# A change to a kernel

A Trainium2 kernel in raw Bass. Each change is traced through the code before it is run; then its result is given, and at the end why.

## The inputs

The reference program's inputs, by name, type and shape:

~~~text
L0_attn_input_states: float32 [4, 256, 256]
L0_attn_in_proj_w: float32 [10304, 256]
L0_attn_conv_w: float32 [6144, 1, 4]
L0_attn_conv_b: float32 [6144]
L0_attn_dt_bias: float32 [64]
L0_attn_A_log: float32 [64]
L0_attn_D: float32 [64]
L0_attn_norm_w: float32 [4096]
L0_attn_out_proj_w: float32 [256, 4096]
L0_ffn_Wr: float32 [32, 256]
L0_ffn_U: float32 [32, 256, 16]
L0_ffn_V: float32 [32, 16, 256]
L0_ffn_attr: float32 [32, 32]
L0_ffn_Wa: float32 [1, 32]
L1_attn_Wq: float32 [256, 256]
L1_attn_bq: float32 [256]
L1_attn_Wk: float32 [256, 256]
L1_attn_bk: float32 [256]
L1_attn_Wv: float32 [256, 256]
L1_attn_bv: float32 [256]
L1_attn_Wo: float32 [256, 256]
L1_attn_bo: float32 [256]
L1_ffn_w_gate: float32 [256, 1024]
L1_ffn_w_up: float32 [256, 1024]
L1_ffn_w_down: float32 [1024, 256]
~~~

## The kernel

This version passes the check below. Parts that the changes do not touch are left out, as marked.

~~~python
from contextlib import ExitStack
import concourse.bass as bass
from concourse import mybir
F32 = mybir.dt.float32
BF16 = mybir.dt.bfloat16
F16 = mybir.dt.float16
U32 = mybir.dt.uint32
ALU = mybir.AluOpType
ACT = mybir.ActivationFunctionType
AX = mybir.AxisListType
P = 128
TOK, BATCH, SEQ, EMB = 1024, 4, 256, 256
TT = TOK // P
KE = EMB // P
HALF = TOK // 2
HT = HALF // P
# ... lines 17 to 22 left out
EXPERTS, RANK = 32, 16
AH, AD = 16, 16
# ... lines 25 to 27 left out
X_SCALE, W_SCALE = 2048.0, 64.0
UNSCALE = 1.0 / (X_SCALE * W_SCALE)
def build(nc, t_in, out):
    ctx = ExitStack()
    with ctx:
        def sb(name, shape, dt=F32):
            return ctx.enter_context(nc.sbuf_tensor(name, shape, dt))
        def sem(name):
            return ctx.enter_context(nc.semaphore(name))
        bank = [ctx.enter_context(nc.psum_tensor(f"bank{i}", [P, 512], F32)) for i in range(8)]
        ident = sb("ident", [P, P])
# ... lines 39 to 47 left out
        expert_no = sb("expert_no", [P, EXPERTS])
# ... lines 49 to 54 left out
        dtr16 = sb("dtr16", [P, 2, KE, HEADS + EXPERTS], F16)
        w_a = sb("w_a", [P, EXPERTS])
        wqk16 = sb("wqk16", [P, 2, 2, KE, 4 * P], F16)
        wv16 = sb("wv16", [P, 2, KE, EMB], F16)
        wo = sb("wo", [P, 4, EMB])
# ... lines 60 to 62 left out
        bv = sb("bv_sb", [P, EMB])
        bo = sb("bo_sb", [P, EMB])
        x = sb("x_sb", [P, TT, EMB])
        xn = sb("xn", [P, TT, EMB])
        x16 = [sb(n, [P, KE, TOK], F16) for n in ("xh", "xl")]
        gff = sb("gff", [P, TT, EMB])
        s0 = sb("s0", [P, TT, EMB])
        s1 = sb("s1", [P, TT, EMB])
# ... lines 71 to 75 left out
        ssq = sb("ssq", [P, 2, HALF])
# ... lines 77 to 80 left out
        wring = sb("wring", [P, 4, 2, KE, P])
        wt16 = sb("wt16", [P, 2, 2, 2, KE, P], F16)
# ... lines 83 to 88 left out
        at = [0]
        def carve(n):
            at[0] += n
            return area[:, at[0] - n:at[0]]
        bt = [carve(TOK) for _ in range(2)]
        ct = [carve(TOK) for _ in range(2)]
        cv = [carve(HALF) for _ in range(2)]
        hs = carve(HALF)
        hT = [carve(HALF).rearrange("p (t c) -> p t c", t=HT) for _ in range(2)]
        sg = [carve(HALF) for _ in range(2)]
        yg = [carve(HALF) for _ in range(2)]
        sq = [carve(HALF) for _ in range(2)]
        r1 = carve(HALF).rearrange("p (t h i) -> p t h i", t=HT, h=4)
        e1 = carve(HALF).rearrange("p (t h i) -> p t h i", t=HT, h=4)
        e2 = carve(HALF).rearrange("p (t h i) -> p t h i", t=HT, h=4)
        ms = carve(HALF).rearrange("p (t h i) -> p t h i", t=HT, h=4)
        mc = carve(HALF).rearrange("p (t h i) -> p t h i", t=HT, h=4)
        early = at[0]
# ... lines 107 to 127 stand in the diff
        vb = carve(1024).rearrange("p (k h d) -> p k h d", k=2, h=AH)
        pr = [carve(512).rearrange("p (q k) -> p q k", q=2) for _ in range(2)]
        pn = [carve(512).rearrange("p (q k) -> p q k", q=2) for _ in range(2)]
        pT = [carve(512).rearrange("p (k q) -> p k q", k=2) for _ in range(2)]
        oT = carve(1024).rearrange("p (n q) -> p n q", n=4)
        nmx = carve(32).rearrange("p (h q) -> p h q", h=AH)
        den = carve(32).rearrange("p (q h) -> p q h", q=2)
        rden = carve(32).rearrange("p (q h) -> p q h", q=2)
        sgu = [carve(512) for _ in range(2)]
        wgu16 = carve(4096).bitcast(F16).rearrange("p (s a k m g c) -> p s a k m g c", s=2, a=2, k=KE, m=4, g=2)
        hm = s0[:, :, :].rearrange("p t e -> p (t e)").rearrange("p (m t) -> p m t", m=4)
        ha = dd[:, :, :].rearrange("p h i -> p (h i)").rearrange("p (m t) -> p m t", m=4)
        hk = gc[:, :, :, :].rearrange("p t g i -> p (t g i)").rearrange("p (m t) -> p m t", m=4)
        g1 = [carve(512) for _ in range(2)]
        cmpb = carve(1536).bitcast(BF16).rearrange("p (n t) -> p n t", n=6)
        wins = carve(1024).bitcast(BF16).rearrange("p (n t) -> p n t", n=4)
        assert at[0] <= AREA
# ... lines 145 to 150 left out
        aw = sb("aw", [P, EXPERTS])
# ... lines 152 to 159 left out
        pool_const = sem("pool_const")
# ... lines 161 to 163 left out
        xT_done = sem("xT_done")
# ... lines 165 to 168 left out
        sc_done = sem("sc_done")
        route_exp = sem("route_exp")
        hu_done = sem("hu_done")
        hug_ready = sem("hug_ready")
        huT_done = sem("huT_done")
        huT_ready = sem("huT_ready")
        moe_done = sem("moe_done")
        gff_ready = sem("gff_ready")
# ... lines 177 to 208 left out
        early16 = sem("early16")
        attn16 = sem("attn16")
        attn_hi = sem("attn_hi")
        cmp_done = sem("cmp_done")
        wins_ready = sem("wins_ready")
# ... lines 214 to 222 left out
        pT_done = sem("pT_done")
        pT_ready = sem("pT_ready")
        pv_done = sem("pv_done")
        pn_ready = sem("pn_ready")
# ... lines 227 to 233 stand in the diff
        hk_ready = sem("hk_ready")
        g1_ready = sem("g1_ready")
        y_ready = sem("y_ready")
        y_out = sem("y_out")
        chain = sem("chain")
        conv_step = sem("conv_step")
        rden_ready = sem("rden_ready")
        ff_step = sem("ff_step")
# ... lines 242 to 249 left out
        def _(sp_):
            sp_.dma_start(x[:, 0:HT, :], x_dram[:, 0:HT, :]).then_inc(x_in, 16)
            sp_.dma_start(x[:, HT:TT, :], x_dram[:, HT:TT, :]).then_inc(x_in, 16)
            for dst, name in ((ident, "ident"), (later, "later"), (chunk, "chunk"), (upto, "upto"), (diag, "diag"),
# ... lines 254 to 260 left out
            sp_.dma_start(dtr[:, :, HEADS:HEADS + EXPERTS], t_in["w_router"].rearrange("(k p) s -> p k s", p=P)).then_inc(const_in, 16)
            sp_.dma_start(w_a[:, :], t_in["w_a"].partition_broadcast(P)).then_inc(moe_in, 16)
            sp_.dma_start(attr.rearrange("p a b -> p (a b)"), t_in["attr"].partition_broadcast(P)).then_inc(moe_in, 16)
            sp_.dma_start(w_u.rearrange("p (k s) -> p k s", k=KE), t_in["w_u"].rearrange("(k p) s -> p k s", p=P)).then_inc(moe_in, 16)
            sp_.dma_start(w_v, t_in["w_v"].rearrange("(k p) e -> p k e", p=P)).then_inc(moe_in, 16)
            base = 2 * INTER
            for g in range(GROUPS):
# ... lines 268 to 272 left out
                if g == 3:
                    sp_.dma_start(w_out, t_in["w_out"].rearrange("(c p) e -> p c e", p=P)).then_inc(wout_in, 16)
                    sp_.dma_start(wv, t_in["wv"].rearrange("(k p) e -> p k e", p=P)).then_inc(wv_in, 16)
# ... lines 276 to 282 left out
            sp_.dma_start(big[:, 0:2048].rearrange("p (k c) -> p k c", k=KE),
                          t_in["w_gate"].rearrange("(k p) c -> p k c", p=P)).then_inc(ff_in, 16)
            sp_.dma_start(big[:, 2048:4096].rearrange("p (k c) -> p k c", k=KE),
# ... lines 286 to 288 left out
            for h in range(2):
                sp_.wait_ge(y_ready, 2 * h + 2)
                sp_.dma_start(out_dram[:, h * HT:(h + 1) * HT, :], s1[:, h * HT:(h + 1) * HT, :]).then_inc(y_out, 16)
            sp_.wait_ge(y_out, 32)
        @block.gpsimd
        def _(pool):
# ... lines 295 to 301 stand in the diff
            pool.memset(ssq[:, :, :], 0.0).then_inc(ssq_done, 1)
            pool.memset(mb[:, :, :, :, :], 0.0).then_inc(pool_const, 1)
            def hi_part(raw_slot, slot, landed):
                pool.wait_ge(w_in[raw_slot], landed)
                pool.tensor_tensor(wt16[:, slot, 0, :, :, :].rearrange("p a k c -> p (a k c)"),
                                   wring[:, raw_slot, :, :, :].rearrange("p a k c -> p (a k c)"),
                                   w_scale[:, :].broadcast_to([P, 2 * KE * P]), ALU.mult)\
                    .then_inc(wh_ready, 1)
            pool.wait_ge(pool_const, 3)
            hi_part(0, 0, 32)
            hi_part(1, 1, 32)
# ... lines 313 to 318 stand in the diff
                    pool.dma_start(wqk[:, i, k, :, 0:AD], t_in[name][k * P:(k + 1) * P, :].rearrange("p (h d) -> p h d", h=AH))\
                        .then_inc(attn_in, 16)
            for b, name in ((bq, "bq"), (bk, "bk")):
                for r in range(4):
# ... lines 323 to 329 left out
            pool.tensor_tensor(wqk16[:, 0, :, :, :].rearrange("p w k c -> p (w k c)"), wqk.rearrange("p w k h d -> p (w k h d)"),
                               w_scale[:, :].broadcast_to([P, 2 * KE * 4 * P]), ALU.mult).then_inc(attn_hi, 1)
            pool.wait_ge(wv_in, 16)
            pool.tensor_tensor(wv16[:, 0, :, :], wv, w_scale[:, :, None].broadcast_to([P, KE, EMB]), ALU.mult).then_inc(attn_hi, 1)
            for w in range(2, GROUPS + 2):
                pool.wait_ge(bcp_done, 4 * (w - 1))
                hi_part(w % 4, w % 2, 32 * (w // 4 + 1))
                if w >= GROUPS - 2:
                    pool.wait_ge(wout_in, 16)
                    c = slice((w - GROUPS + 2) * (CT // 4), (w - GROUPS + 3) * (CT // 4))
                    pool.tensor_tensor(w_out[:, c, :], w_out[:, c, :], norm_w[:, c, None].broadcast_to([P, CT // 4, EMB]), ALU.mult)\
                        .then_inc(pool_const, 1)
# ... lines 342 to 350 left out
            def m_last(half, p, n):
# ... lines 352 to 357 left out
                pool.tensor_tensor(mc, ms, d[:, None, :, :].broadcast_to([P, HT, 4, CS]), ALU.add).then_inc(m_ready, 1)
            def add_square(half, n, s):
                pool.wait_ge(sq_ready, n + 1)
                pool.wait_ge(ssq_done, n + 1)
                pool.tensor_tensor(ssq[:, half, :], ssq[:, half, :], sq[s % 2], ALU.add).then_inc(ssq_done, 1)
# ... lines 363 to 389 left out
            for half in range(2):
                body(half, 0, False)
                with pool.Fori(1, NJ - 1) as j:
                    body(half, j, False)
# ... lines 394 to 424 stand in the diff
            act.activation(sd[:, :], mv[:, :, 1], ACT.Sqrt, bias=eps_ln[:, :]).then_inc(act_step, 1)
            act.wait_ge(xT_done, 1)
            for i in range(4):
                act.activation(x16[0][:, i // 2, (i % 2) * HALF:(i % 2 + 1) * HALF], bank[i][:, :], ACT.Copy, scale=X_SCALE)\
# ... lines 429 to 432 left out
            act.activation(sp[1], sp[1], ACT.Exp, scale=-1.0).then_inc(act_step, 1)
# ... lines 434 to 436 left out
            act.activation(decay[:, :, :], sp[2], ACT.Ln).then_inc(act_step, 1)
            act.wait_ge(suffix_done, 1)
            act.activation(decay[:, :, :], bank[5][:, :], ACT.Exp).then_inc(decay_ready, 1)
# ... lines 440 to 453 stand in the diff
                    act.wait_ge(bc_silu, 4 * g + u - 1)
                tile = INTER // P + (u // 2) * GROUPS + g
                act.activation(cv[u % 2], bank[u][:, :], ACT.Identity, scale=conv_w[:, tile, TAPS - 1:TAPS],
                               bias=conv_b[:, tile:tile + 1]).then_inc(bc_tap, 1)
            def bc_silu_of(g, u):
                act.wait_ge(bc_conv, 4 * g + u + 1)
                dst = (bt, ct)[u // 2][g % 2]
                act.activation(dst[:, (u % 2) * HALF:(u % 2 + 1) * HALF], cv[u % 2], ACT.Silu).then_inc(bc_silu, 1)
            def g_blocks(g):
                act.wait_ge(g_done, g + 1)
                for i in range(2):
                    src = bank[4 + i][:, :].rearrange("p (t c) -> p t c", t=HT)
                    for q in range(4):
                        last = act.activation(gc[32 * q:32 * q + 32, i * HT:(i + 1) * HT, g, :],
                                              src[32 * q:32 * q + 32, :, 32 * q:32 * q + 32], ACT.Copy)
                last.then_inc(g_ready, 1)
            for g in range(GROUPS + 1):
                for u in range(4):
                    if g < GROUPS:
# ... lines 473 to 480 stand in the diff
                act.activation(cv[0], bank[0][:, :], ACT.Identity, scale=conv_w[:, bass.ds(c, 1), TAPS - 1],
                               bias=conv_b[:, bass.ds(c, 1)]).then_inc(tap_done, 1)
            def silu_gate(n, s):
                act.wait_ge(gate_done, n + 1)
                act.activation(sg[s % 2], bank[1][:, :], ACT.Silu, scale=UNSCALE).then_inc(sg_ready, 1)
            def silu_hidden(n):
                act.wait_ge(conv_done, n + 1)
                act.activation(hs, cv[0], ACT.Silu).then_inc(hs_ready, 1)
# ... lines 489 to 493 left out
            def place(n, q):
                act.wait_ge(m_ready, n + 1)
                if isinstance(n, int) and n == 0:
                    act.wait_ge(pool_const, 9)
                else:
                    act.wait_ge(y_done, 2 * n - 1)
                for r in range(4):
                    last = act.activation(mb[32 * r:32 * r + 32, q % 2, :, :, 32 * r:32 * r + 32],
                                          mc[32 * r:32 * r + 32, :, :, :], ACT.Copy)
# ... lines 503 to 538 left out
            act.activation(rstd[:, :], bank[0][:, 0:TT], ACT.Sqrt, scale=1.0 / INTER, bias=eps_rms[:, :]).then_inc(act_step, 1)
            act.wait_ge(dve_step, 4)
            act.activation(sd[:, :], mv[:, :, 1], ACT.Sqrt, bias=eps_ln[:, :]).then_inc(act_step, 1)
            act.wait_ge(xT_done, 2)
            for i in range(4):
                act.activation(x16[0][:, i // 2, (i % 2) * HALF:(i % 2 + 1) * HALF], bank[i][:, :], ACT.Copy, scale=X_SCALE)\
# ... lines 545 to 548 left out
            with act.Fori(0, 2) as hf:
                for gt in range(2):
                    b = u = 2 * hf + gt
                    for i in range(4):
                        act.wait_ge(qkv_done, 5 * b + i + 1)
                        for n in range(2):
                            last = act.activation((qT, kT)[i // 2][:, 2 * (i % 2) + n, :], bank[i % 3][:, n * SEQ:(n + 1) * SEQ],
                                                  ACT.Identity, scale=UNSCALE * (0.25, 1.0)[i // 2],
                                                  bias=(bq4, bk)[i // 2][:, 2 * (i % 2) + n:2 * (i % 2) + n + 1])
                        last.then_inc(qk_ready, 1)
                    for h in range(AH):
                        act.wait_ge(mx_ready, b * AH + h + 1)
                        if h >= 2:
                            act.wait_ge(pn_ready, b * AH + h - 1)
                        for q in range(2):
# ... lines 564 to 576 stand in the diff
                            .then_inc(oT_ready, 1)
                act.wait_ge(kept_used, 2 * hf + 2)
                for i in range(2):
                    act.activation(g1[i], bank[6 + i][:, :], ACT.Silu).then_inc(g1_ready, 1)
        @block.vector
        def _(dve):
            steps = [0]
            def link(ins):
                ins.then_inc(chain, 1)
                steps[0] += 1
                dve.wait_ge(chain, steps[0])
# ... lines 588 to 596 left out
            def lo_part(slot, raw_slot, w):
                dve.wait_ge(wh_ready, w + 1)
                dve.scalar_tensor_tensor(wt16[:, slot, 1, :, :, :].rearrange("p a k c -> p (a k c)"),
                                         wring[:, raw_slot, :, :, :].rearrange("p a k c -> p (a k c)"), W_SCALE,
                                         wt16[:, slot, 0, :, :, :].rearrange("p a k c -> p (a k c)"),
                                         ALU.mult, ALU.subtract).then_inc(wl_ready, 1)
            def split(hi, lo, raw):
                link(dve.tensor_scalar(hi, raw, W_SCALE, None, ALU.mult))
                return dve.scalar_tensor_tensor(lo, raw, W_SCALE, hi, ALU.mult, ALU.subtract)
            def x_lo(n):
                for i in range(4):
                    dve.wait_ge(xh_ready, 4 * n + i + 1)
                    d = (slice(None), i // 2, slice((i % 2) * HALF, (i % 2 + 1) * HALF))
                    dve.scalar_tensor_tensor(x16[1][d], bank[i][:, :], X_SCALE, x16[0][d], ALU.mult, ALU.subtract)\
                        .then_inc(x16_ready, 1)
            def ln_apply():
                link(dve.reciprocal(rstd[:, :], sd[:, :]))
                for t in range(TT):
                    dve.tensor_scalar(xn[:, t, :], x[:, t, :], mv[:, t, 0:1], rstd[:, t:t + 1],
                                      ALU.subtract, ALU.mult).then_inc(ln_tile, 1)
# ... lines 617 to 621 left out
            split(dtr16[:, 0, :, :], dtr16[:, 1, :, :], dtr).then_inc(early16, 1)
            link(dve.tensor_scalar(conv_w[:, :, :], conv_w[:, :, :], UNSCALE, None, ALU.mult))
            x_lo(0)
            dve.wait_ge(moe_in, 16 * 4)
            split(wu16[:, 0, :, :].rearrange("p k c -> p (k c)"), wu16[:, 1, :, :].rearrange("p k c -> p (k c)"), w_u)\
                .then_inc(early16, 1)
            dve.wait_ge(dt_done, 1)
            dve.scalar_tensor_tensor(sp[0], bank[4][:, :].rearrange("p (t h) -> p t h", t=TT), UNSCALE,
                                     dt_bias[:, None, :].broadcast_to([P, TT, HEADS]), ALU.mult, ALU.add).then_inc(dve_step, 1)
            dve.wait_ge(act_step, 3)
            dve.tensor_scalar(sp[2], sp[1], 1.0, None, ALU.add).then_inc(dve_step, 1)
            dve.wait_ge(dve_step, 3)
            link(dve.tensor_scalar(adt[:, :, :], sp[2], -1.0, 1e-30, ALU.add, ALU.max))
# ... lines 635 to 640 left out
            link(dve.tensor_tensor(dts[:, :, :], dts[:, :, :], adt[:, :, :], ALU.add))
            link(dve.scalar_tensor_tensor(dts[:, :, :], sp[0], 0.0, dts[:, :, :], ALU.max, ALU.add))
            link(dve.tensor_scalar(a_row[:, :], a_row[:, :], -1.0, None, ALU.mult))
            dve.tensor_tensor(adt[:, :, :], dts[:, :, :], a_row[:, None, :].broadcast_to([P, TT, HEADS]),
                              ALU.mult).then_inc(adt_ready, 1)
            lo_part(0, 0, 0)
            lo_part(1, 1, 1)
            dve.wait_ge(sc_done, 1)
            link(dve.tensor_scalar(sc, bank[6][:, 0:TT * EXPERTS].rearrange("p (t s) -> p t s", t=TT), UNSCALE, None, ALU.mult))
            for t in range(TT):
                last = dve.max(top[:, t, :], sc[:, t, :])
            link(last)
            for t in range(TT):
                last = dve.max_index(topi[:, t, :], top[:, t, :], sc[:, t, :])
            link(last)
            dve.tensor_tensor(pe_, sc, top[:, :, 0:1].broadcast_to([P, TT, EXPERTS]), ALU.subtract)
            dve.wait_ge(moe_in, 16 * 4)
            link(dve.tensor_tensor(awt, attr, w_a[:, None, :].broadcast_to([P, EXPERTS, EXPERTS]), ALU.mult))
            link(dve.tensor_reduce(aw[:, :], awt, AX.X, ALU.add))
            link(dve.tensor_copy(topf[:, :, :], topi[:, :, :]))
            dve.tensor_copy(rsum[3][:, :], topf[:, :, 0]).then_inc(route_exp, 1)
            for i in range(2):
                last = dve.tensor_tensor(sel[i], expert_no[:, None, :].broadcast_to([P, TT, EXPERTS]),
                                         topf[:, :, i:i + 1].broadcast_to([P, TT, EXPERTS]), ALU.is_equal)
            link(last)
            link(dve.tensor_tensor(sel[0], sel[0], sel[1], ALU.add))
            dve.wait_ge(act_step, 7)
            link(dve.tensor_scalar(aw[:, :], aw[:, :], 1.0, None, ALU.add))
            link(dve.reciprocal(aw[:, :], aw[:, :]))
            link(dve.tensor_reduce(rsum[0][:, :], pe_, AX.X, ALU.add))
            link(dve.reciprocal(rsum[1][:, :], rsum[0][:, :]))
            link(dve.tensor_tensor(pe_, pe_, rsum[1][:, :, None].broadcast_to([P, TT, EXPERTS]), ALU.mult))
            link(dve.tensor_tensor(pe_, pe_, sel[0], ALU.mult))
            link(dve.tensor_reduce(rsum[0][:, :], pe_, AX.X, ALU.add))
            link(dve.tensor_scalar(rsum[0][:, :], rsum[0][:, :], 1e-8, None, ALU.add))
            link(dve.reciprocal(rsum[1][:, :], rsum[0][:, :]))
            link(dve.tensor_tensor(pe_, pe_, rsum[1][:, :, None].broadcast_to([P, TT, EXPERTS]), ALU.mult))
            link(dve.tensor_tensor(sel[1], pe_, aw[:, None, :].broadcast_to([P, TT, EXPERTS]), ALU.mult))
            link(dve.tensor_reduce(rsum[2][:, :], sel[1], AX.X, ALU.add))
# ... lines 680 to 689 stand in the diff
                s = src.rearrange("p (b t) -> p b t", b=2)
                for k in range(1, TAPS):
                    ins = dve.scalar_tensor_tensor(d[:, :, k:SEQ], s[:, :, 0:SEQ - k], w(TAPS - 1 - k),
                                                   d[:, :, k:SEQ], ALU.mult, ALU.add)
# ... lines 694 to 697 left out
            dve.scalar_tensor_tensor(wqk16[:, 1, :, :, :].rearrange("p w k c -> p (w k c)"), wqk.rearrange("p w k h d -> p (w k h d)"),
                                     W_SCALE, wqk16[:, 0, :, :, :].rearrange("p w k c -> p (w k c)"), ALU.mult, ALU.subtract)\
                .then_inc(attn16, 1)
            dve.scalar_tensor_tensor(wv16[:, 1, :, :], wv, W_SCALE, wv16[:, 0, :, :], ALU.mult, ALU.subtract).then_inc(attn16, 1)
            for g in range(GROUPS):
                for u in range(4):
                    if u == 3:
                        lo_part(g % 2, (g + 2) % 4, g + 2)
                    dve.wait_ge(bc_tap, 4 * g + u + 1)
# ... lines 707 to 712 stand in the diff
            def hidden_conv(c, n):
                dve.wait_ge(tap_done, n + 1)
                k = 0
                for ins in conv(cv[0], bank[0][:, :], lambda k: conv_w[:, bass.ds(c, 1), k], conv_done):
# ... lines 717 to 723 left out
            def m_middle(n, q, half):
                dve.wait_ge(e2d_ready, n + 1)
                dve.wait_ge(m_ready, n)
                dve.tensor_tensor(ms, e1, e2, ALU.add).then_inc(m_add, 1)
# ... lines 728 to 762 left out
            dve.wait_ge(gff_ready, TT)
            for t in range(TT):
                last = dve.scalar_tensor_tensor(s0[:, t, :], s0[:, t, :], rstd[:, t:t + 1], gff[:, t, :], ALU.mult, ALU.mult)
            link(last)
            link(dve.tensor_tensor(x[:, :, :], x[:, :, :], s0[:, :, :], ALU.add))
# ... lines 768 to 770 left out
            x_lo(1)
            dve.wait_ge(ff_in, 48)
            for a in range(2):
                raw = w_gu[:, a * 2048:(a + 1) * 2048]
# ... lines 775 to 781 stand in the diff
                    b = u = 2 * hf + gt
                    dve.wait_ge(qkv_done, 5 * b + 5)
                    for k in range(2):
                        last = dve.scalar_tensor_tensor(vb[:, k, :, 0:AD],
                                                        bank[1][:, k * EMB:(k + 1) * EMB].rearrange("p (h d) -> p h d", h=AH),
# ... lines 787 to 805 stand in the diff
                            dve.wait_ge(s_done, b * AH + h + 1)
                            dve.tensor_reduce(nmx[:, h, :], bank[h % 2][:, :].rearrange("p (q k) -> p q k", q=2),
                                              AX.X, ALU.max, negate=True).then_inc(mx_ready, 1)
# ... lines 809 to 820 stand in the diff
                        last = dve.tensor_tensor(s1[:, bass.ds(hf * HT + 2 * gt + q, 1), :].rearrange("p a e -> p (a e)"),
                                                 bank[q][:, 0:EMB], bo[:, :], ALU.add)
                    last.then_inc(s1_ready, 1)
                for i in range(2):
                    dve.wait_ge(g1_ready, 2 * hf + i + 1)
                    dve.wait_ge(s1_ready, 2 * hf + 2)
                    s = s1[:, bass.ds(hf * HT + 2 * i, 2), :]
                    dve.tensor_tensor(s, s, g1[i].rearrange("p (t e) -> p t e", t=2), ALU.mult).then_inc(fin_step, 1)
                    dve.wait_ge(fin_step, 2 * hf + i + 1)
                    dve.tensor_tensor(s, s, x[:, bass.ds(hf * HT + 2 * i, 2), :], ALU.add).then_inc(y_ready, 1)
        @block.tensor
        def _(pe):
            def ln_transposes(n):
                for t in range(TT):
                    pe.wait_ge(ln_tile, n * TT + t + 1)
                    for k in range(KE):
                        last = pe.transpose(bank[2 * k + t // HT][:, (t % HT) * P:(t % HT + 1) * P],
                                            xn[:, t, k * P:(k + 1) * P], ident[:, :])
                last.then_inc(xT_done, 1)
            pe.wait_ge(const_in, 16 * 16)
            ln_transposes(0)
            def product(dst, left, right):
                for k in range(KE):
                    for i, (a, b) in enumerate(((0, 0), (0, 1), (1, 0))):
                        last = pe.matmul(dst, left(a, k), right(b, k), start=(k == 0 and i == 0), stop=(k == KE - 1 and i == 2))
                return last
            def x_cols(c0, n):
                return lambda i, k: x16[i][:, k, c0:c0 + n] if isinstance(c0, int) else x16[i][:, k, bass.ds(c0, n)]
            pe.wait_ge(x16_ready, 4)
            pe.wait_ge(early16, 1)
            for t in range(TT):
                last = product(bank[4][:, t * HEADS:(t + 1) * HEADS], x_cols(t * P, P), lambda i, k: dtr16[:, i, k, 0:HEADS])
            last.then_inc(dt_done, 1)
            for t in range(TT):
                last = product(bank[6][:, t * EXPERTS:(t + 1) * EXPERTS], x_cols(t * P, P),
                               lambda i, k: dtr16[:, i, k, HEADS:HEADS + EXPERTS])
            last.then_inc(sc_done, 1)
            pe.wait_ge(adt_ready, 1)
# ... lines 859 to 882 stand in the diff
                pe.wait_ge(wl_ready, g + 1)
                if g >= 1:
                    pe.wait_ge(bc_conv, 4 * g + u - 3)
                product(bank[u][:, :], lambda i, k: wt16[:, g % 2, i, u // 2, k, :], x_cols((u % 2) * HALF, HALF)).then_inc(bcp_done, 1)
            def g_product(g):
                pe.wait_ge(bc_silu, 4 * g + 4)
                pe.wait_ge(g_ready, g)
                if g == 0:
                    pe.wait_ge(decay_ready, 1)
                for t in range(TT):
# ... lines 893 to 905 stand in the diff
                r = r1.rearrange("p t h i -> p (t h i)")
                pe.matmul(bank[4][:, :], later[:, :], r, start=True, stop=False)
                pe.matmul(bank[4][:, :].rearrange("p (a i) -> p a i", i=CS), ident_b[:, :],
                          future[:, None, :].broadcast_to([P, 16, CS]), start=False, stop=True)
                pe.matmul(bank[5][:, :], chunk[:, :], r, start=True, stop=True).then_inc(seg_done, 1)
            def project(i, s, half, done):
                product(bank[i][:, :], lambda part, k: wt16[:, s % 2, part, i, k, :], x_cols(half * HALF, HALF)).then_inc(done, 1)
# ... lines 913 to 920 left out
            def body(half, j, last_body):
                for s in range(4):
# ... lines 923 to 928 left out
                    for t in range(HT):
                        last = pe.transpose(bank[2][:, t * P:(t + 1) * P], hs[:, t * P:(t + 1) * P], ident[:, :])
# ... lines 931 to 955 left out
            def project_out(c, n, s):
                pe.wait_ge(yg_ready, n + 1)
                w = w_out[:, bass.ds(c, 1), :].rearrange("p a e -> p (a e)")
                for t in range(HT):
                    last = pe.matmul(bank[6 + t // 2][:, (t % 2) * EMB:(t % 2 + 1) * EMB], yg[s % 2][:, t * P:(t + 1) * P],
                                     w, start=False, stop=False, skip_group_check=True)
                last.then_inc(out_done, 1)
            pe.wait_ge(pool_const, 13)
# ... lines 964 to 978 left out
            with pe.Fori(0, 2) as hf:
                zero_sums()
                for gt in range(2):
# ... lines 982 to 992 stand in the diff
                            last = pe.matmul(bank[6 + t // 2][:, (t % 2) * EMB:(t % 2 + 1) * EMB], hk[:, m, t * P:(t + 1) * P],
                                             w_down[:, m, gt, :], start=False, stop=False, skip_group_check=True)
                        if m == 3:
                            last.then_inc(kept_used, 1)
                    def scores(h):
                        r, n = h % 4, h // 4
                        if h >= 2:
                            pe.wait_ge(p_ready, b * AH + h - 1)
# ... lines 1001 to 1004 left out
                    def turn(h):
                        pe.wait_ge(pn_ready, b * AH + h + 1)
                        if h >= 1:
                            pe.wait_ge(pT_ready, b * AH + h)
                        for k in range(2):
                            for q in range(2):
                                last = pe.transpose(bank[2][:, (2 * k + q) * P:(2 * k + q + 1) * P],
                                                    pn[h % 2][:, q, k * P:(k + 1) * P], ident[:, :])
                        last.then_inc(pT_done, 1)
                    def weigh(h):
                        r, n = h % 4, h // 4
                        if h == 8:
                            pe.wait_ge(hm_ready, 4 * u + 4)
                        pe.wait_ge(pT_ready, b * AH + h + 1)
# ... lines 1019 to 1022 left out
                    for i in range(4):
                        if i == 3:
                            pe.wait_ge(qk_ready, 4 * b + 1)
                        for n in range(2):
                            c0 = (2 * (i % 2) + n) * P
                            last = product(bank[i % 3][:, n * SEQ:(n + 1) * SEQ],
                                           lambda part, k: wqk16[:, part, i // 2, k, c0:c0 + P], x_cols(x0, SEQ))
                        last.then_inc(qkv_done, 1)
                    pe.wait_ge(qk_ready, 4 * b + 2)
                    for i in range(2):
                        last = product(bank[1][:, i * EMB:(i + 1) * EMB], x_cols(x0 + i * P, P), lambda part, k: wv16[:, part, k, :])
# ... lines 1034 to 1040 stand in the diff
                    for i in range(AH + 2):
# ... lines 1042 to 1048 stand in the diff
                            weigh(i - 2)
                        if i >= 15:
                            down(i - 15)
                    down(3)
                    for n in range(4):
                        if n % 2 == 0:
                            pe.wait_ge(oT_ready, 2 * b + n // 2 + 1)
                        for q in range(2):
                            last = pe.matmul(bank[q][:, 0:EMB], oT[:, n, q * P:(q + 1) * P], wo[:, n, :],
# ... lines 1058 to 1060 left out
                pe.wait_ge(g1_ready, 2 * hf + 2)
_F32_INS = {
    "x": (TOK, EMB), "w_in": (EMB, PROJ), "w_out": (INTER, EMB), "conv_w": (P, CONV_T, TAPS), "conv_b": (P, CONV_T),
    "norm_w": (P, CT), "dt_bias": (1, HEADS), "a_log": (1, HEADS), "d": (1, HEADS), "w_router": (EMB, EXPERTS),
    "w_a": (1, EXPERTS), "attr": (1, EXPERTS * EXPERTS), "w_u": (EMB, EXPERTS * RANK), "w_v": (EXPERTS * RANK, EMB),
    "wq": (EMB, EMB), "wk": (EMB, EMB), "wv": (EMB, EMB), "wo": (EMB, EMB), "bq": (4, AD, 4), "bk": (4, AD, 4),
    "bv": (1, EMB), "bo": (1, EMB), "w_gate": (EMB, FF), "w_up": (EMB, FF), "w_down": (FF, EMB),
}
_CONST_INS = {"ident": (P, P), "later": (P, P), "chunk": (P, P), "upto": (P, CS), "diag": (P, CS), "expert_no": (P, EXPERTS)}
_BF16_INS = {"future": (P, CS), "ident_b": (P, P)}
def kernel(**inputs):
# ... lines 1072 to 1079 left out
    data = {
        "x": a[m + "input_states"].reshape(TOK, EMB),
# ... lines 1082 to 1091 left out
        "attr": a[f + "attr"].reshape(1, EXPERTS * EXPERTS),
        "w_u": a[f + "U"].transpose(1, 0, 2).reshape(EMB, EXPERTS * RANK),
        "w_v": a[f + "V"].reshape(EXPERTS * RANK, EMB),
        "wq": a[q + "Wq"].T, "wk": a[q + "Wk"].T, "wv": a[q + "Wv"].T, "wo": a[q + "Wo"].T,
        "bq": a[q + "bq"].reshape(4, 4, AD).transpose(1, 2, 0),
        "bk": a[q + "bk"].reshape(4, 4, AD).transpose(1, 2, 0),
        "bv": a[q + "bv"].reshape(1, EMB), "bo": a[q + "bo"].reshape(1, EMB),
# ... lines 1099 to 1103 left out
    data["ident"] = (k == j).astype(np.float32)
# ... lines 1105 to 1108 left out
    data["expert_no"] = np.broadcast_to(np.arange(EXPERTS, dtype=np.float32), (P, EXPERTS))
# ... lines 1110 to 1117 left out
    out = nc.dram_tensor("out_dram", (TOK, EMB), F32, kind="ExternalOutput").ap()
    build(nc, aps, out)
    r = run(nc, [arrays], core_ids=[0])
    return r.results[0]["out_dram"].reshape(BATCH, SEQ, EMB)
~~~

## The check

Each version is built for the chip and then run in the instruction-level simulator with its race detector on. The run must end, and the outputs must be finite and agree with the reference within bounds. A version can fail by a data race, a semaphore race, a deadlock, NaN or inf, wrong values, a read of memory that it has not written, or a refusal by the build. The simulator fills memory that was never written with NaN and refuses most reads of bytes that still belong to an earlier tile. The race detector takes semaphore waits and drains, with what follows from them, as order. Queue order serves between TensorE's matmuls and transposes, except in the row-tile case below; on another engine it does not order a compute instruction's write after an earlier compute instruction's read, whatever the distance. It also counts as data races, when nothing orders them, two engines on one PSUM bank and 32-partition quadrant, reads included; two matmuls from different row tiles of one tiling mode into one bank and quadrant; and two Pool instructions in which different Q7 cores both read or both write the same 16 partitions, the cores being counted from each operand's start partition. A wait on an engine's compute instruction covers its earlier compute instructions. Most reads of SBUF or PSUM bytes last written under another tensor's name are refused, padding included.

## Change 1, to the kernel above

~~~diff
--- before.py
+++ after.py
@@ -107,21 +107,23 @@
         mb = carve(2 * HT * 4 * P).rearrange("p (s t h i) -> p s t h i", s=2, t=HT, h=4)
         assert at[0] <= AREA
         at[0] = 0
-        hug = [carve(512) for _ in range(2)]
-        huT = [carve(512) for _ in range(2)]
-        w_u = s1[:, 0:4, :].rearrange("p t e -> p (t e)")
-        wu16 = carve(KE * EXPERTS * RANK).bitcast(F16).rearrange("p (s k c) -> p s k c", s=2, k=KE)
         dtr = carve(KE * (HEADS + EXPERTS)).rearrange("p (k c) -> p k c", k=KE)
-        wv = s1[:, 4:6, :]
-        w_v = carve(4 * EMB).rearrange("p (k e) -> p k e", k=4)
         attr = carve(EXPERTS * EXPERTS).rearrange("p (a b) -> p a b", a=EXPERTS)
         awt = carve(EXPERTS * EXPERTS).rearrange("p (a b) -> p a b", a=EXPERTS)
         sp = [carve(TT * HEADS).rearrange("p (t h) -> p t h", t=TT) for _ in range(3)]
-        assert at[0] >= 4 * TOK + 3 * HALF
-        wqk = carve(2 * KE * 4 * P).rearrange("p (w k h d) -> p w k h d", w=2, k=KE, h=AH)
+        assert at[0] <= 4 * TOK
+        at[0] = 4 * TOK + 3 * HALF
+        hug = [carve(512) for _ in range(2)]
+        huT = [carve(512) for _ in range(2)]
+        w_v = carve(4 * EMB).rearrange("p (k e) -> p k e", k=4)
+        wu16 = carve(KE * EXPERTS * RANK).bitcast(F16).rearrange("p (s k c) -> p s k c", s=2, k=KE)
+        at[0] += HALF
         sc, pe_, sel0, sel1 = [carve(TT * EXPERTS).rearrange("p (t s) -> p t s", t=TT) for _ in range(4)]
         sel = [sel0, sel1]
         assert at[0] <= early
+        w_u = s1[:, 0:4, :].rearrange("p t e -> p (t e)")
+        wv = s1[:, 4:6, :]
+        wqk = xn[:, :, :].rearrange("p t e -> p (t e)").rearrange("p (w k h d) -> p w k h d", w=2, k=KE, h=AH)
         at[0] = 0
         qT = carve(1024).rearrange("p (n t) -> p n t", n=4)
         kT = carve(1024).rearrange("p (n t) -> p n t", n=4)
@@ -227,7 +229,7 @@
         oT_ready = sem("oT_ready")
         wo_done = sem("wo_done")
         s1_ready = sem("s1_ready")
-        gu_done = sem("gu_done")
+        gate_up_done = sem("gate_up_done")
         sgu_ready = sem("sgu_ready")
         hm_ready = sem("hm_ready")
         ha_ready = sem("ha_ready")
@@ -295,7 +297,6 @@
             pool.memset(ones[:, :], 1.0).then_inc(pool_const, 1)
             pool.memset(zeros[:, :], 0.0).then_inc(pool_const, 1)
             pool.memset(w_scale[:, :], W_SCALE).then_inc(pool_const, 1)
-            pool.memset(wqk, 0.0).then_inc(pool_const, 1)
             pool.memset(wo[:, :, :], 0.0).then_inc(pool_const, 1)
             pool.memset(bq[:, :], 0.0).then_inc(pool_const, 1)
             pool.memset(bk[:, :], 0.0).then_inc(pool_const, 1)
@@ -313,6 +314,8 @@
             pool.wait_ge(const_in, 16 * 16)
             pool.tensor_tensor(dd[:, :, :], diag[:, None, :].broadcast_to([P, HEADS, CS]),
                                d_row[:, :, None].broadcast_to([P, HEADS, CS]), ALU.mult).then_inc(pool_const, 1)
+            pool.wait_ge(xT_done, 1)
+            pool.memset(wqk, 0.0).then_inc(pool_const, 1)
             pool.wait_ge(pool_const, 9)
             for i, name in ((0, "wq"), (1, "wk")):
                 for k in range(KE):
@@ -394,31 +397,13 @@
                 body(half, NJ - 1, True)
             with pool.Fori(0, 2) as hf:
                 for gt in range(2):
-                    b = u = 2 * hf + gt
+                    b = 2 * hf + gt
                     for h in range(AH):
                         if h >= 2:
                             pool.wait_ge(pT_done, b * AH + h - 1)
                         pool.wait_ge(rden_ready, b * AH + h + 1)
                         pool.tensor_tensor(pn[h % 2], pr[h % 2], rden[:, :, h, None].broadcast_to([P, 2, SEQ]), ALU.mult)\
                             .then_inc(pn_ready, 1)
-                        w, c = [wins[:, i, :] for i in range(4)], [cmpb[:, i, :] for i in range(6)]
-                        if h == 9:
-                            pool.wait_ge(cmp_done, 6 * u + 3)
-                            pool.tensor_tensor(w[0], c[0], c[1], ALU.add)
-                            pool.tensor_tensor(w[1], c[2], c[0], ALU.subtract)
-                        if h == 10:
-                            pool.tensor_tensor(w[2], c[1], c[2], ALU.add).then_inc(ff_step, 1)
-                        if h == 11:
-                            pool.wait_ge(cmp_done, 6 * u + 5)
-                            pool.tensor_tensor(w[3], c[3], c[4], ALU.add).then_inc(ff_step, 1)
-                            pool.wait_ge(ff_step, 2 * u + 2)
-                            pool.tensor_tensor(w[0], w[0], c[3], ALU.add)
-                        if h == 12:
-                            pool.tensor_tensor(w[1], w[1], c[4], ALU.add)
-                            pool.wait_ge(cmp_done, 6 * u + 6)
-                            pool.tensor_tensor(w[2], c[5], w[2], ALU.subtract)
-                        if h == 13:
-                            pool.tensor_tensor(w[3], w[3], c[5], ALU.add).then_inc(wins_ready, 1)
         @block.scalar
         def _(act):
             act.wait_ge(dve_step, 1)
@@ -440,14 +425,6 @@
             act.wait_ge(route_exp, 1)
             act.activation(pe_, pe_, ACT.Exp).then_inc(act_step, 1)
             act.activation(aw[:, :], aw[:, :], ACT.Exp, scale=-1.0).then_inc(act_step, 1)
-            for t in range(TT):
-                act.wait_ge(huT_done, t + 1)
-                act.activation(huT[t % 2], bank[2 + t % 2][:, :], ACT.Copy).then_inc(huT_ready, 1)
-                if t >= 1:
-                    act.wait_ge(moe_done, t)
-                    act.activation(gff[:, t - 1, :], bank[6 + (t - 1) % 2][:, 0:EMB], ACT.Silu).then_inc(gff_ready, 1)
-            act.wait_ge(moe_done, TT)
-            act.activation(gff[:, TT - 1, :], bank[6 + (TT - 1) % 2][:, 0:EMB], ACT.Silu).then_inc(gff_ready, 1)
             def bc_first_tap(g, u):
                 act.wait_ge(bcp_done, 4 * g + u + 1)
                 if 4 * g + u >= 2:
@@ -473,8 +450,14 @@
                         bc_first_tap(g, u)
                     if (g, u) != (0, 0) and (g < GROUPS or u == 0):
                         bc_silu_of(g if u else g - 1, (u - 1) % 4)
+                    if g < TT and u == 1:
+                        act.wait_ge(huT_done, g + 1)
+                        act.activation(huT[g % 2], bank[7][:, :], ACT.Copy).then_inc(huT_ready, 1)
                 if g >= 1:
                     g_blocks(g - 1)
+                if g < TT:
+                    act.wait_ge(moe_done, g + 1)
+                    act.activation(gff[:, g, :], bank[6][:, 0:EMB], ACT.Silu).then_inc(gff_ready, 1)
             def first_tap(c, n):
                 act.wait_ge(hid_done, n + 1)
                 act.wait_ge(hs_ready, n)
@@ -564,13 +547,14 @@
                             last = act.activation(pr[h % 2][:, q, :], bank[h % 2][:, q * SEQ:(q + 1) * SEQ], ACT.Exp,
                                                   bias=nmx[:, h, q:q + 1], accum_out=den[:, q, h:h + 1])
                         last.then_inc(p_ready, 1)
-                        if h in (0, 2, 4, 6):
-                            act.wait_ge(gu_done, 4 * u + h // 2 + 1)
-                            act.activation(sgu[h // 2 % 2], bank[4][:, :], ACT.Silu, scale=UNSCALE).then_inc(sgu_ready, 1)
-                        if h in (2, 4, 6, 8):
-                            m = h // 2 - 1
+                        if h in (4, 5, 7, 8):
+                            m = (4, 5, 7, 8).index(h)
                             act.wait_ge(hm_ready, 4 * u + m + 1)
                             act.activation(ha[:, m, :], hm[:, m, :], ACT.Abs).then_inc(ha_ready, 1)
+                        if h in (0, 4):
+                            for m in (h // 2, h // 2 + 1):
+                                act.wait_ge(gate_up_done, 8 * u + 2 * h // 2 + m % 2 + 1)
+                                act.activation(sgu[m % 2], bank[4 + m % 2][:, :], ACT.Silu, scale=UNSCALE).then_inc(sgu_ready, 1)
                     for i in range(2):
                         act.wait_ge(pv_done, b * AH + 8 * i + 8)
                         act.activation(oT[:, 2 * i:2 * i + 2, :].rearrange("p n q -> p (n q)"), bank[3 + i][:, :], ACT.Copy)\
@@ -680,10 +664,10 @@
             link(dve.tensor_scalar(rsum[2][:, :], rsum[2][:, :], 0.2, 0.9, ALU.mult, ALU.add))
             link(dve.tensor_scalar(rsum[2][:, :], rsum[2][:, :], UNSCALE, None, ALU.mult))
             link(dve.tensor_tensor(pe_, pe_, rsum[2][:, :, None].broadcast_to([P, TT, EXPERTS]), ALU.mult))
-            for t in range(TT):
+            def weigh_experts(t):
                 dve.wait_ge(hu_done, t + 1)
                 dve.tensor_tensor(hug[t % 2].rearrange("p (s r) -> p s r", s=EXPERTS),
-                                  bank[t % 2][:, :].rearrange("p (s r) -> p s r", s=EXPERTS),
+                                  bank[6][:, :].rearrange("p (s r) -> p s r", s=EXPERTS),
                                   pe_[:, t, :, None].broadcast_to([P, EXPERTS, RANK]), ALU.mult).then_inc(hug_ready, 1)
             def conv(dst, src, w, last_sem):
                 d = dst.rearrange("p (b t) -> p b t", b=2)
@@ -707,6 +691,8 @@
                     tile = INTER // P + (u // 2) * GROUPS + g
                     for ins in conv(cv[u % 2], bank[u][:, :], lambda k: conv_w[:, tile, k:k + 1], bc_conv):
                         link(ins)
+                    if u == 0:
+                        weigh_experts(g)
             def transposed(n, s):
                 dve.wait_ge(t_done, n + 1)
                 dve.tensor_copy(hT[s % 2], bank[2][:, :].rearrange("p (t c) -> p t c", t=HT)).then_inc(hT_ready, 1)
@@ -775,7 +761,8 @@
                 hi, lo = [wgu16[:, i, a, :, :, :, :].rearrange("p k m g c -> p (k m g c)") for i in range(2)]
                 split(hi, lo, raw).then_inc(ff16, 1)
             link(dve.memset(vb, 0.0))
-            pairs, cmp_at = [(0, 1), (0, 2), (1, 2), (0, 3), (1, 3), (2, 3)], (5, 7, 8, 9, 10, 11)
+            pairs = [(0, 1), (0, 2), (1, 2), (0, 3), (1, 3), (2, 3)]
+            w, c = [wins[:, i, :] for i in range(4)], [cmpb[:, i, :] for i in range(6)]
             keep = ((2.0, ALU.is_ge), (1.0, ALU.is_ge), (0.0, ALU.is_ge), (1.0, ALU.is_le))
             with dve.Fori(0, 2) as hf:
                 for gt in range(2):
@@ -787,19 +774,33 @@
                                                                    UNSCALE, bv[:, :].rearrange("p (h d) -> p h d", h=AH), ALU.mult, ALU.add)
                     last.then_inc(v_ready, 1)
                     def feed_forward(h):
-                        if h in (0, 2, 4, 6):
-                            m = h // 2
-                            dve.wait_ge(sgu_ready, 4 * u + m + 1)
-                            dve.scalar_tensor_tensor(hm[:, m, :], bank[5][:, :], UNSCALE, sgu[m % 2], ALU.mult, ALU.mult)\
+                        if h in (2, 3, 6, 7):
+                            m = (2, 3, 6, 7).index(h)
+                            dve.wait_ge(gate_up_done, 8 * u + 4 * (m // 2) + 3 + m % 2)
+                            dve.scalar_tensor_tensor(hm[:, m, :], bank[4 + m % 2][:, :], UNSCALE, sgu[m % 2], ALU.mult, ALU.mult)\
                                 .then_inc(hm_ready, 1)
-                        if h in cmp_at:
-                            i = cmp_at.index(h)
-                            dve.wait_ge(ha_ready, 4 * u + pairs[i][1] + 1)
-                            dve.tensor_tensor(cmpb[:, i, :], ha[:, pairs[i][0], :], ha[:, pairs[i][1], :], ALU.is_ge)                                .then_inc(cmp_done, 1)
+                        for i in range(6):
+                            if h == (5, 8, 9, 9, 10, 10)[i]:
+                                dve.wait_ge(ha_ready, 4 * u + pairs[i][1] + 1)
+                                dve.tensor_tensor(c[i], ha[:, pairs[i][0], :], ha[:, pairs[i][1], :], ALU.is_ge).then_inc(cmp_done, 1)
+                        if h == 11:
+                            dve.wait_ge(cmp_done, 6 * u + 6)
+                            dve.tensor_tensor(w[0], c[0], c[1], ALU.add)
+                            dve.tensor_tensor(w[1], c[2], c[0], ALU.subtract)
+                            dve.tensor_tensor(w[2], c[1], c[2], ALU.add).then_inc(ff_step, 1)
+                        if h == 12:
+                            dve.wait_ge(ff_step, 2 * u + 1)
+                            dve.tensor_tensor(w[0], w[0], c[3], ALU.add)
+                            dve.tensor_tensor(w[1], w[1], c[4], ALU.add)
+                            dve.tensor_tensor(w[3], c[3], c[4], ALU.add).then_inc(ff_step, 1)
+                        if h == 13:
+                            dve.wait_ge(ff_step, 2 * u + 2)
+                            dve.tensor_tensor(w[2], c[5], w[2], ALU.subtract)
+                            dve.tensor_tensor(w[3], w[3], c[5], ALU.add).then_inc(wins_ready, 1)
                         if h in (14, 15):
                             dve.wait_ge(wins_ready, u + 1)
                             for m in (2 * h - 28, 2 * h - 27):
-                                dve.scalar_tensor_tensor(hk[:, m, :], wins[:, m, :], keep[m][0], hm[:, m, :], keep[m][1], ALU.mult)\
+                                dve.scalar_tensor_tensor(hk[:, m, :], w[m], keep[m][0], hm[:, m, :], keep[m][1], ALU.mult)\
                                     .then_inc(hk_ready, 1)
                     for h in range(AH + 2):
                         if h < AH:
@@ -809,12 +810,12 @@
                         if h >= 2:
                             dve.wait_ge(pT_done, b * AH + h - 1)
                             dve.tensor_copy(pT[h % 2].rearrange("p k q -> p (k q)"), bank[2][:, :]).then_inc(pT_ready, 1)
-                        if h > 6:
+                        if h > 7:
                             feed_forward(h)
                         if h < AH:
                             dve.wait_ge(p_ready, b * AH + h + 1)
                             dve.reciprocal(rden[:, :, h], den[:, :, h]).then_inc(rden_ready, 1)
-                        if h <= 6:
+                        if h <= 7:
                             feed_forward(h)
                     dve.wait_ge(wo_done, b + 1)
                     for q in range(2):
@@ -859,24 +860,17 @@
             pe.matmul(bank[5][:, :], later[:, :], adt[:, :, :].rearrange("p t h -> p (t h)"), start=True, stop=True)\
                 .then_inc(suffix_done, 1)
             def expert_up(t):
-                product(bank[t % 2][:, :], x_cols(t * P, P), lambda i, k: wu16[:, i, k, :]).then_inc(hu_done, 1)
-            pe.wait_ge(early16, 2)
-            expert_up(0)
-            expert_up(1)
-            for t in range(TT):
+                pe.wait_ge(gff_ready, t)
+                product(bank[6][:, :], x_cols(t * P, P), lambda i, k: wu16[:, i, k, :]).then_inc(hu_done, 1)
+            def expert_turn(t):
                 pe.wait_ge(hug_ready, t + 1)
-                if t >= 2:
-                    pe.wait_ge(huT_ready, t - 1)
                 for c in range(4):
-                    last = pe.transpose(bank[2 + t % 2][:, c * P:(c + 1) * P], hug[t % 2][:, c * P:(c + 1) * P], ident[:, :])
+                    last = pe.transpose(bank[7][:, c * P:(c + 1) * P], hug[t % 2][:, c * P:(c + 1) * P], ident[:, :])
                 last.then_inc(huT_done, 1)
-                if t + 2 < TT:
-                    expert_up(t + 2)
+            def expert_down(t):
                 pe.wait_ge(huT_ready, t + 1)
-                if t >= 2:
-                    pe.wait_ge(gff_ready, t - 1)
                 for c in range(4):
-                    last = pe.matmul(bank[6 + t % 2][:, 0:EMB], huT[t % 2][:, c * P:(c + 1) * P], w_v[:, c, :],
+                    last = pe.matmul(bank[6][:, 0:EMB], huT[t % 2][:, c * P:(c + 1) * P], w_v[:, c, :],
                                      start=(c == 0), stop=(c == 3))
                 last.then_inc(moe_done, 1)
             def bc_project(g, u):
@@ -893,13 +887,20 @@
                     last = pe.matmul(bank[4 + t // HT][:, (t % HT) * P:(t % HT + 1) * P], bt[g % 2][:, t * P:(t + 1) * P],
                                      ct[g % 2][:, t * P:(t + 1) * P], start=True, stop=True)
                 last.then_inc(g_done, 1)
-            pe.wait_ge(gff_ready, TT)
             for g in range(GROUPS + 1):
                 if g < GROUPS:
-                    for u in range(4):
-                        bc_project(g, u)
+                    bc_project(g, 0)
+                    if g == 0:
+                        pe.wait_ge(early16, 2)
+                    expert_up(g)
+                    bc_project(g, 1)
+                    bc_project(g, 2)
+                    expert_turn(g)
+                    bc_project(g, 3)
                 if g >= 1:
                     g_product(g - 1)
+                if g < TT:
+                    expert_down(g)
             def segments(n):
                 pe.wait_ge(r1_ready, n + 1)
                 pe.wait_ge(exp_done, n)
@@ -982,11 +983,12 @@
                     b = u = 2 * hf + gt
                     x0 = hf * HALF + gt * SEQ
                     def up(m, part):
-                        if part == 0 and m >= 1:
-                            pe.wait_ge(hm_ready, 4 * u + m)
-                        last = product(bank[4 + part][:, :], lambda i, k: wgu16[:, i, part, k, m, gt, :], x_cols(hf * HALF, HALF))
                         if part == 1:
-                            last.then_inc(gu_done, 1)
+                            pe.wait_ge(sgu_ready, 4 * u + m + 1)
+                        elif m >= 2:
+                            pe.wait_ge(hm_ready, 4 * u + m - 1)
+                        product(bank[4 + m % 2][:, :], lambda i, k: wgu16[:, i, part, k, m, gt, :], x_cols(hf * HALF, HALF))\
+                            .then_inc(gate_up_done, 1)
                     def down(m):
                         pe.wait_ge(hk_ready, 4 * u + m + 1)
                         for t in range(HT):
@@ -1034,7 +1036,7 @@
                     last.then_inc(qkv_done, 1)
                     pe.wait_ge(ff16, 2)
                     up(0, 0)
-                    up(0, 1)
+                    up(1, 0)
                     pe.wait_ge(qk_ready, 4 * b + 4)
                     scores(0)
                     pe.wait_ge(v_ready, b + 1)
@@ -1042,7 +1044,7 @@
                         if i + 1 < AH:
                             scores(i + 1)
                         if 1 <= i <= 6:
-                            up((i + 1) // 2, (i + 1) % 2)
+                            up(*((0, 1), (1, 1), (2, 0), (3, 0), (2, 1), (3, 1))[i - 1])
                         if 1 <= i <= AH:
                             turn(i - 1)
                         if i >= 2:
~~~

### Trace

1. Hunks in order.
- Area layout: `dtr`, `attr`, `awt`, `sp` start at 0; `hug`, `huT`, `w_v`, `wu16` start at `4 * TOK + 3 * HALF`; `sc` to `sel1` follow; `wqk` moves into `xn`.
- `gu_done` becomes `gate_up_done`.
- Pool: the `wqk` memset moves behind `xT_done`; the comparison sums on `wins` leave Pool.
- ACT: the eight-tile expert loop goes; the `huT` copy (bank 7) and the `gff` Silu (bank 6) join the group loop; the feed-forward heads move.
- DVE: `weigh_experts(t)` reads bank 6 and runs at `u == 0` of each group; `feed_forward` gets new heads and the window sums.
- PE: `expert_up` writes bank 6, `expert_turn` bank 7, `expert_down` bank 6, all inside the group loop; `up` alternates banks 4 and 5 by `m % 2`.

2. Area sums, in floats. Bank 4 holds `TT * HEADS` = 512 columns, so HEADS is 64. `dtr` takes 2·96 = 192, `attr` 1024, `awt` 1024, `sp` 3·512: 3776, within 4096. Then `hug` 5632–6655, `huT` 6656–7679, `w_v` 7680–8703, `wu16` 8704–9727, a gap of 512, and `sc` to `sel1` 10240–11263. `early` is 12288. Both asserts hold.

3. Do `bt`/`ct`, now over `dtr`, `attr`, `awt`, `sp`, overwrite live data? The first write is `bc_silu_of(0, 0)`, behind `act.wait_ge(bc_conv, 1)`. That DVE increment follows all the DVE ops that read `attr`, `awt`, `sp` and `dtr`. Closed. `hug`, `huT`, `w_v` and `wu16` lie under `hT`, `sg`, `yg` and `sq`, whose printed writers (`hT`, `sg`) wait for PE products issued after the expert work. The writers of `yg` and `sq` are left out.

4. Is `wqk` in `xn` safe? LN tiles are written to `xn` by DVE and read by the first transposes. `pool.wait_ge(xT_done, 1)` covers those reads, and through them the LN writes. The memset increments `pool_const` before `pool.wait_ge(pool_const, 9)`, so the count is kept and the DMA into `wqk` comes after it. Allocated name `xn` is unchanged. The second `ln_apply` is on DVE after the `wqk16` low part, and DVE's own `chain` waits in the group loop between the two cover the low part's read of `wqk`; Pool's high part precedes that through `attn_hi`, whose wait is in a left-out line.

5. Deadlock in the group loop, g = 0. PE: `bc_project(0,0)`, `expert_up(0)`, `bc_project(0,1)`, `(0,2)`, then `hug_ready` 1. DVE convolves u = 0 after `bc_tap` 1, then `weigh_experts(0)` with `hu_done` 1. ACT at u = 1 waits for `huT_done` 1, which needs only that. PE then does `bc_project(0,3)` and `expert_down(0)` behind `huT_ready` 1; ACT waits for `moe_done` 1. For g = 4: `g_product(3)` needs `bc_silu` 16, given at ACT's u = 0, and `g_ready` 3, given at the end of ACT's trip 3. For g = 7 the shape is the same, and at trip 8 the guard `g < TT` drops the experts. No cycle.

6. Reuse of bank 6 within the loop. `expert_up(g)` waits for `gff_ready` g, so ACT's read of tile g-1 is done. `expert_down(g)` follows `expert_turn(g)`, which waited for `hug_ready` g+1, so DVE's read is done. Bank 7: `expert_turn(g+1)` comes after `expert_down(g)`, which waited for `huT_ready` g+1. These close for g ≥ 1.

7. Who else used bank 6 before `expert_up(0)`? PE writes the router scores there:
`last = product(bank[6][:, t * EXPERTS:(t + 1) * EXPERTS], ...)` with `sc_done`. DVE reads them:
`dve.wait_ge(sc_done, 1)` then `link(dve.tensor_scalar(sc, bank[6][:, 0:TT * EXPERTS]...`.
Does PE wait for that read before `expert_up(0)`? After `sc_done`, PE waits for `adt_ready` 1, given by the DVE op before `lo_part(0, 0, 0)`. Then `bc_project(0, 0)` waits for `wl_ready` 1, given by `lo_part(0, 0, 0)`; `g >= 1` is false, so no `bc_conv` wait. Then `early16` 2 is waited for, both increments being earlier still on DVE. Then `gff_ready` 0 is met at once. The product writes all 512 columns of bank 6.

8. The DVE order is `adt_ready`, `lo_part(0, 0, 0)`, `lo_part(1, 1, 1)`, then the read of bank 6. Every DVE increment PE has waited for precedes the read in the queue. A wait on an engine's compute instruction covers its earlier compute instructions, not later ones. Could another engine carry the order? `lo_part` depends on Pool through `wh_ready`, which says nothing of the score read. The nearest increment after the read is on `chain`, which PE does not wait for in the printed lines, and the lines between the score product and `expert_up(0)` are all printed. The old code first wrote bank 6 after the scores in `expert_down(0)`, behind `huT_ready`, hence behind `hug_ready`, after the score read. That protection left with the move.

9. So TensorE's write and VectorE's read of bank 6 are unordered, in all quadrants. The Trainium skill's PSUM page states that two engines on one bank and quadrant at once raise a collision and are not arbitrated. Even without overlap, the columns 0–255 that hold the scores are overwritten with expert values. Time does not enter for the detector: no semaphore path exists.

10. Feed-forward, briefly. `up` runs (0,0), (1,0), (0,1), (1,1), (2,0), (3,0), (2,1), (3,1), so `gate_up_done` reaches 8u+1 to 8u+8. ACT at h = 0 waits for 8u+1 and 8u+2, at h = 4 for 8u+5 and 8u+6. DVE waits for 8u+3, 8u+4, 8u+7, 8u+8. These match. PE's up product waits for `sgu_ready` before overwriting the gate, and the gate m ≥ 2 waits for `hm_ready` 4u+m-1. The `wins` sums chain through `ff_step` 2u+1 and 2u+2 on one engine. No fault appears there.

11. The forecast is a data race, certain on every schedule: `expert_up(0)` writes bank 6 with nothing behind DVE's read of the router scores. It is met early, before any later phase.

Verdict before the run: it fails with a data race (chance of passing: 4 in 100).

### Result

The version failed with a data race.

~~~text
PsumBankConflict: PSUM bank conflict (core 0): PE WRITE(bank6) and the earlier DVE READ(bank6) both use PSUM bank 6, partitions 0-31, and nothing orders them: the earlier instruction is DVE instruction #51 and engine PE is only synchronized with DVE instructions through #49.
Prior Instruction I-2124 : DVE TensorScalarPtr wait:S[sc_done]>=1 out=[dt.float32@area_set+10240:[[16384, 128], [1, 256]]] in=[dt.float32@bank6_set:[[512, 128], [1, 256]], 0.00000762939453125] op0=AluOpType.mult reverse0=False op1=AluOpType.bypass reverse1=False apply_transpose=False is_tensor_scalar_addr=False is_scalar_tensor_tensor=False is_tensor_tensor_scan=False negate_second_output=False  update:S[chain]++1
Current Instruction I-3726 :  PE Matmult wait:S[gff_ready]>=0 out=[dt.float32@bank6_set:[[512, 128], [1, 512]]] in=[dt.float16@area_set+17408:[[32768, 128], [1, 512]], dt.float16@xh_set:[[2048, 128], [1, 128]]] start_tensor_calc=True stop_tensor_calc=False tile_size=(128, 128) tile_position=(0, 0) 
~~~

## Trying a fix

Steps 7 and 8 found this. The message's DVE READ is the router-score `tensor_scalar`, instruction #51; PE is synchronized only through #49, while `expert_up(0)` writes 512 columns of bank 6. One repair is a PE wait on a DVE increment after that read; `route_exp` is the first one printed beyond `chain`.

~~~diff
--- before.py
+++ after.py
@@ -893,4 +893,5 @@
                     if g == 0:
                         pe.wait_ge(early16, 2)
+                        pe.wait_ge(route_exp, 1)
                     expert_up(g)
                     bc_project(g, 1)
~~~

`route_exp` 1 follows the score read in DVE's queue, so the wait orders all of bank 6 before `expert_up(0)`. DVE reaches it with `sc_done`, DMAs and Pool's first two high parts, none of which needs later PE work, so no cycle arises. Later tiles keep `gff_ready`. The remaining risk is a second fault in the moved `wqk`, the reused area or the feed-forward, partly behind left-out lines; the printed waits there appear to close. Chance of passing: 85 in 100.

The patched version passed the check.

The pass confirms that the wait on `route_exp` orders DVE's score read before `expert_up(0)`, and that no second fault shows in the check; the patched version was not run on a chip. It cures the fault and keeps the whole change. It orders somewhat more than the read needs: the first expert product and the PE work behind it now also follow `max`, `max_index` and the `awt` sums. A semaphore of its own on the score read would ask for less.

## Why change 1 failed

By the check's rule, a wait on an engine's compute instruction covers its earlier compute instructions, never later ones. Before the change `expert_up` used banks 0 and 1, and bank 6 was first rewritten by the expert-down matmul behind `huT_ready`, which follows `hug_ready` and so the score read.

A chip is exposed too: the Trainium skill's PSUM page says that a TensorE write and a VectorE read of one bank and quadrant at the same time collide without arbitration, and a late read would take expert values for scores. How often the two meet there was not measured.

The trace in hindsight. The forecast was right, and by the real cause; steps 7 and 8 decided it and hold. Recounted: 8 tiles of 32 experts give 256 columns, area offsets run to 11264 of 12288 with `sc` at 10240 as in the message, and `gate_up_done` rises by 8 per `u`. Step 3 left the writers of `yg` and `sq` open, and step 4 rested on an unprinted `attn_hi` wait. The patched version, which differs from the failing one only in one PE wait, settles both for the check, along with the group-loop order and the feed-forward counts. The trace named no second fault, and none showed.

To carry over. When a product moves to a PSUM bank that an earlier phase still uses, list the waits its engine has passed and check that for each engine that read the bank one of them was given by its last read or by something ordered after that read, not merely by the same engine.
